# A change to a kernel

A Trainium2 kernel in raw Bass. Each change is traced through the code before it is run; then its result is given, and at the end why.

## The inputs

From the reference program:

~~~python
kernel_name = 'mk_xattn_ffn_d1_seqx_r2_876ec2'
~~~

The reference program's inputs, by name, type and shape:

~~~text
x: float32 [4, 1024, 512]
ctx_1024: float32 [4, 2048, 512]
mask_BxS_bf1: bool [4, 1024]
L0_xattn_W_q: float32 [512, 512]
L0_xattn_W_k: float32 [512, 512]
L0_xattn_W_v: float32 [512, 512]
L0_xattn_W_o: float32 [512, 512]
L0_ffn_rhs: float32 [512, 512]
~~~

## The kernel

This version passes the check below. Parts that the changes do not touch are left out, as marked.

~~~python
import math
from contextlib import ExitStack
import concourse.bass as bass
from concourse import mybir
F32, F32R, BF16, U8, I32 = mybir.dt.float32, mybir.dt.float32r, mybir.dt.bfloat16, mybir.dt.uint8, mybir.dt.int32
ALU, ACT, AX = mybir.AluOpType, mybir.ActivationFunctionType, mybir.AxisListType
B, SQ, SK, D, H = 4, 1024, 2048, 512, 16
DH = D // H
G = 4
P = 128
KC = D // P
QB = 512
KT = SK // P
STEPS = 2 * KT
LAG = 2
RING = 4
CTX_HALF = 256
ROWS = 256
EPS = 1e-5
ROUND = 1.5 * 2 ** 23
CLIP = 50.0
SAFE_NORMS = 0.0
CREDIT = 1
THIRDS = 3
BOTH = {
# ... lines 26 to 38 left out
FIRST_BATCH = {
# ... lines 40 to 43 left out
ENDING = {
# ... lines 45 to 49 left out
ENDING_LAST = {
# ... lines 51 to 72 left out
    def add(slot, *events):
        plan[slot] = list(events) + plan[slot]
# ... lines 75 to 87 left out
PIECES = "KVXQOTFNRU"
SOON = "KQXNOF"
STAGE_C = ("O", "T", "F", "orows", "load_xr", "quant", "whole", "out")
AHEAD = (("load_raw", 2), ("split", 2))
PER_BATCH = ("N", "bound", "flag")
DIRECT, DIRECT_LAST = (15,), (14, 15)
D_BANK = 6
ROW_TILES = 12
ROW_EVENTS = ("O", "norm", "quant", "whole", "T", "F", "add")
ROW_PAIRS = (
# ... lines 98 to 101 left out
ROWS_AT = {event: {row[e]: n for n, row in enumerate(ROW_PAIRS)} for e, event in enumerate(ROW_EVENTS)}
def order_of_the_bank():
    users = []
    for pair in range(G * KT):
        users += [(event, ROWS_AT[event][pair]) for event in "OTF" if pair in ROWS_AT[event]]
        if pair % (KT // 2) == 0:
            users.append(("denoms", pair // (KT // 2)))
    users.append(("denoms", 2 * G))
    return dict(zip(users[1:], users))
D_BEFORE = order_of_the_bank()
ROW_LOADS = {0: 0, 1: 5, 2: 5, 3: 5, 4: 1, 5: 1, 6: 7, 7: 7, 8: 2, 9: 2, 10: 6, 11: 6}
class Segment:
    def __init__(self, s, a, b, c, prev, batch, part):
        self.s, self.a, self.b, self.c = s, a, b, c
        self.prev = prev
        self.batch, self.part = batch, part
        self.last_a = a and batch == B - 2 and part == G - 1
        self.final = b and not a
        self.halves = [((2 * part + h) % G, part // 2) if self.final else (part, h) for h in range(2)]
        plan = {} if not a else {**(BOTH if c else FIRST_BATCH), **(ENDING_LAST if part == G - 1 else ENDING)} if b else alone(s)
        self.plan = {slot: [p for p in events if self.keeps(p)] for slot, events in plan.items()}
        self.direct = [() if not self.final else DIRECT if qb == 0 or part < G - 1 else DIRECT_LAST for qb in range(2)]
        self.added = [[kt for kt in range(KT) if kt not in steps] for steps in self.direct]
        self.adds = [len(kts) - 1 for kts in self.added]
    def keeps(self, p):
        if p[0] in STAGE_C:
            return self.c
        if p[0] in PER_BATCH:
            return self.a and self.part == G - 1
        return self.a and not (self.last_a and p in AHEAD)
    def at(self, slot):
        return self.plan.get(slot, [])
    def pieces(self, slot):
        return [p for p in self.at(slot) if p[0] in PIECES]
    def count(self, *kinds):
        return sum(p[0] in kinds and not (p[0] in "VO" and p[-1]) for slot in range(STEPS) for p in self.at(slot))
    def has(self, *event):
        return sum(p == event for slot in range(STEPS) for p in self.at(slot))
    def opens(self, p):
        return self.part == 0 and (p[0] == "Q" or p[1] == 0)
    def tiles(self):
        out = []
        for slot in range(STEPS):
            for p in self.pieces(slot):
                if p[0] not in "VO" or p[-1] == 0:
                    out.append(p[:-1] if p[0] in "VO" else p)
        return out
    def nth(self, *tile):
        ended = [p[:-1] if p[0] in "VO" else p for slot in range(STEPS) for p in self.pieces(slot) if p[0] not in "VO" or p[-1] == THIRDS - 1]
        return ended.index(tile) + 1
    def adds_to(self, qb, kt):
        return sum(self.adds[:qb]) + max(self.added[qb].index(kt), 1)
SEGMENTS = []
for rows in ([(1, 0, 0, 0, -1, c) for c in range(G)], [(1, 1, 0, int(c > 0), 0, c) for c in range(G)],
             [(1, 1, 1, 1, b, c) for b in range(1, B - 1) for c in range(G)],
             [(0, 1, 0, 1, B - 1, c) for c in range(G)], [(0, 0, 0, 1, B, G)]):
    for row in rows:
        SEGMENTS.append(Segment(len(SEGMENTS), *row))
FIRST_B, FIRST_C = (min(s for s, g in enumerate(SEGMENTS) if on(g)) for on in (lambda g: g.b, lambda g: g.c))
for before, segment in zip(SEGMENTS, SEGMENTS[1:]):
    segment.before = before
EVACUATED = {"K": "lo_done", "Q": "lo_done", "X": "lo_done", "V": "v_copied", "O": "x1_done", "T": "qT_copied", "F": "y_scaled",
             "N": "norms_read", "R": "scale_copied", "U": "rhs_copied"}
class Tile:
    def __init__(self, seg, key, bank, done, before):
        self.s, self.key, self.bank = seg.s, key, bank
        self.freed = EVACUATED[key[0]]
        self.done = done
        self.before = before
def lay_out_tiles():
    last, table, ring = {}, {}, 0
    for seg in SEGMENTS:
        done, turn = {}, 0
        for key in seg.tiles():
            if not seg.b:
                bank = ring % 7
                ring += 1
            elif seg.a and key[0] in "VO":
                bank = D_BANK
            else:
                bank = 4 + turn % 2
                turn += 1
            freed = EVACUATED[key[0]]
            done[freed] = done.get(freed, 0) + (2 if key[0] == "N" else 1)
            table[seg.s, key] = last[bank] = Tile(seg, key, bank, done[freed], last.get(bank))
    return table
TILES = lay_out_tiles()
LAST_ALONE = {this.bank: this for this in TILES.values() if not SEGMENTS[this.s].b}
LAST_BOTH = {this.bank: this for this in TILES.values() if SEGMENTS[this.s].b}
STAGED = 12
COUNTS = {
    **{f"x_loaded{n}": (lambda g, n=n: 16 * (g.has("load_x", n) + g.has("load_x", n + 2) + (g.s == 0))) for n in range(2)},
    "raw_loaded0": lambda g: 16 * g.has("load_raw", 2), "raw_loaded1": lambda g: 16 * (g.has("load_raw", 1) + (g.s == 0)),
    "orows_loaded": (0, 0, 32), "xr_loaded": (0, 0, 32),
    **{f"k_loaded{n}": (lambda g: 64 * g.b * (1 + g.final)) for n in range(4)},
    **{f"v_loaded{n}": (lambda g: 16 * g.b * (1 + g.final)) for n in range(4)},
    "q_loaded0": (0, 64, 0), "q_loaded1": (0, 64, 0),
    **{f"{part}_stored{n}": (lambda seg, n=n: 0 if not seg.a else 16 * STAGED // 4 if not seg.b else 16 * STAGED // 2 if n < 2 else 0)
       for part in ("hi", "lo") for n in range(4)},
    "v_stored": (64, 0, 0), "o_stored": (0, 64, 0), "y_stored": (0, 0, 32),
    "bound_gathered": lambda g: 16 * g.count("bound"),
    "denoms_spread": (0, 32, 0), "recips_stored": (0, 32, 0), "recips_loaded": (0, 32, 0),
    "scores_full": (0, 64, 0), "step_summed": (0, 32, 0), "acc_summed": lambda g: g.b * sum(len(steps) > 0 for steps in g.direct), "denoms_full": (0, 2, 0),
    "tile_full": lambda g: len(g.tiles()),
    "squared": lambda g: g.count("K", "Q"),
    "exp_done": (0, 64, 0), "ctx_hi_done": lambda g: g.count("split"), "hi_done": lambda g: g.count("K", "Q", "X"),
    "v_copied": lambda g: g.count("V"), "qT_copied": lambda g: g.count("T"), "scale_copied": lambda g: g.count("R"), "rhs_copied": lambda g: g.count("U"),
    "denoms_copied": (0, 2, 0), "sums_copied": (0, 2, 0),
    "norms_read": lambda g: 2 * g.count("N"), "bound_ready": lambda g: g.count("bound"), "flag_ready": lambda g: g.count("flag"),
    "add_done": lambda g: g.b * sum(g.adds), "ctx_split": lambda g: g.count("split"), "lo_done": lambda g: g.count("K", "Q", "X"),
    "recips_ready": (0, 2, 0),
    "dve_chain": lambda g: 2 * g.count("stats", "O") + 4 * g.count("quant"), "var_ready": lambda g: g.count("stats", "O"), "xn_ready": lambda g: g.count("apply"),
    "x1_done": lambda g: g.count("O"), "rounded": lambda g: g.count("quant"), "q8_ready": lambda g: g.count("whole"), "y_scaled": lambda g: g.count("F"),
    "probs_ready": (0, 64, 0), "maxed": lambda g: g.count("K", "Q"), "folded": lambda g: sum(not g.opens(p) for slot in range(STEPS) for p in g.pieces(slot) if p[0] in "KQ"),
    "rstd_ready": lambda g: g.count("stats", "O"), "y_added": lambda g: g.count("F"),
    "attn_normed": (0, 2, 0), "attn_hi": (0, 2, 0), "attn_split": (0, 2, 0),
}
class Counter:
    def __init__(self, sems, s):
        self.sems, self.s = sems, s
    def per(self, name, seg):
        if callable(COUNTS[name]):
            return COUNTS[name](seg)
        a, b, c = COUNTS[name]
        return a * seg.a + b * seg.b + c * seg.c
    def wait_alone(self, eng, name, k):
        self.wait(eng, name, k)
        eng.sem_inc(self.sems["waits_alone"], 1)
    def wait(self, eng, name, k):
        value = CREDIT + sum(self.per(name, g) for g in SEGMENTS[:self.s]) + k
        if value >= 1:
            eng.wait_ge(self.sems[name], value)
def program(nc, x, ctxT, mask, wqT, wkT, wvT, woT, rhsT, out):
    es = ExitStack()
    with es:
        def sb(name, shape, dt=F32):
            return es.enter_context(nc.sbuf_tensor(name, shape, dt))
        def pb(name, shape, dt=F32):
            return es.enter_context(nc.psum_tensor(name, shape, dt))
        def sem(name):
            return es.enter_context(nc.semaphore(name))
        k_parts = nc.dram_tensor("k_parts", (B * G, 2, P, SK), F32).ap()
        q_parts = nc.dram_tensor("q_parts", (B * G, 2, P, SQ), F32).ap()
        v_parts = nc.dram_tensor("v_parts", (B * G, P, KT, P), F32).ap()
        o_parts = nc.dram_tensor("o_parts", (B * G, 2, P, SQ), F32).ap()
        recip_row = nc.dram_tensor("recip_row", (G, QB), F32).ap()
        w_hi = {n: sb(f"w{n}_hi", [P, KC, D], F32R) for n in "qkvo"}
# ... lines 249 to 265 left out
        ctx_lo = sb("ctx_lo", [P, KC, CTX_HALF], F32R)
        stage_hi = sb("stage_hi", [P, 2, ROWS], F32R)
        stage_lo = sb("stage_lo", [P, 2, ROWS], F32R)
        v_stage = sb("v_stage", [P, D])
        row_hi = sb("row_hi", [P, KC, ROWS], F32R)
        row_lo = sb("row_lo", [P, KC, ROWS], F32R)
        x_in = sb("x_in", [P, D])
        xr = sb("xr", [P, D])
# ... lines 274 to 285 left out
        def o_split(seg, k):
            return (w_hi["k"][:, k, :], w_lo["k"][:, k, :]) if seg.final else (denoms[:, :].bitcast(F32R), sums[:, :])
# ... lines 288 to 293 left out
        norms = sb("norms", [H, 2])
        squares = sb("squares", [P, 2, ROWS], BF16)
        kmax = sb("kmax", [P, KC, P], BF16)
        qmax = sb("qmax", [P, KC, P], BF16)
# ... lines 298 to 307 left out
        def stage_of(seg, n):
            hi, lo, bufs = (stage_hi, stage_lo, 2) if seg.b else (stages_alone[:, 0], stages_alone[:, 1], 4)
            return hi[:, n % bufs, :], lo[:, n % bufs, :], n % bufs, n // bufs
        class Buffers:
            def __init__(self, seg, t):
                self.raw, self.hi, self.lo, self.x_in = raw, ctx_hi, ctx_lo, x_in[:, :]
                if not seg.b and t % 2:
                    self.raw = alone_area[:, 0:KC * CTX_HALF].rearrange("p (k t) -> p k t", k=KC)
                    self.hi, self.lo = split_alone[:, 0], split_alone[:, 1]
                    self.x_in = alone_area[:, 2 * D:3 * D]
# ... lines 318 to 321 left out
        def bank_of(seg, key):
            bank = TILES[seg.s, key].bank
            return scores[:, bank, :] if bank < 4 else tile[:, bank - 4, :]
        names = list(COUNTS)
        sems = {n: sem(n) for n in names}
# ... lines 327 to 332 left out
        CHUNKS = [slice(0, 2), slice(2, KC)]
        WIDTHS = [slice(0, P), slice(P, 2 * P), slice(2 * P, D)]
# ... lines 335 to 338 left out
        NCONST = 6
        def runs(body, between):
            for s, seg in enumerate(SEGMENTS):
                if s in (FIRST_B, FIRST_C):
                    between(Counter(sems, s))
                body(seg, Counter(sems, s))
        LAST = (B - 2) * SQ // P
        NROWS, FULL = 2 * SQ // P, ROW_TILES
# ... lines 347 to 352 left out
        def f_x1(n):
            return (xr, x_in)[n % 2][:, :] if n < FULL else acc[:, n % 4, :]
        def f_n(n):
            return (normed, v_stage)[n % 2][:, :] if n < FULL else probs[:, 0, n % 4, :]
        def f_q8(n):
            return raw[:, n % 2, :].bitcast(BF16) if n < FULL else end_bf[:, 0, n % 4, :]
        def f_qT(n):
            return (raw[:, 2 + n % 2, :].bitcast(BF16) if n < FULL else end_bf[:, 1, n % 4, :]).rearrange("p (k t) -> p k t", k=KC)
        f_hi, f_lo = (w[:, :, :].rearrange("p k t -> p (k t)")[:, 0:QB] for w in (row_hi, row_lo))
        f_names = [f"{name}{n}" for name, count in (("x_loaded", 2), ("x_last", 4), ("y_stored", 2)) for n in range(count)] + [f"rows_loaded{n}" for n in range(8)] + \
            ["o_full", "x1_done", "chain", "var_ready", "rstd_ready", "shifted", "applied", "inv_ready", "rounded", "q8_ready", "t_full", "qT_copied", "f_full",
# ... lines 364 to 366 left out
        def one(ap, n):
            return ap[:, n % 4:n % 4 + 1]
        def row_tile(seg, pair, event):
            return ROWS_AT[event].get(KT * seg.part + pair) if seg.final else None
        def score_banks(seg, slot, pair):
            if not seg.final:
                return scores[:, 2 * pair:2 * pair + 2, :]
            turn = (2 * (STEPS * seg.part + slot) + pair) % 3
            return (scores[:, 0:2, :], scores[:, 2:4, :], tile[:, 0:2, :])[turn]
        def residual(dve, link, n, src):
            if n < FULL:
                dve.wait_ge(fs[f"x_loaded{n % 2}"], 16 * (n // 2 + 1))
            else:
                dve.wait_ge(fs[f"x_last{n % 4}"], 16)
            dve.wait_ge(fs["o_full"], n + 1)
            nc.vector.scalar_tensor_tensor(f_x1(n), src, mask_f[:, LAST + n:LAST + n + 1], f_x1(n), ALU.mult, ALU.add) \
                .then_inc(fs["x1_done"], 1)
            dve.wait_ge(fs["x1_done"], n + 1)
            link(nc.vector.bn_stats(f_stats[:, n % 4, :], f_x1(n)))
            link(nc.vector.bn_aggr(f_mean_var[:, n % 4, :], f_stats[:, n % 4, :]))
            nc.vector.tensor_scalar(one(f_var, n), f_mean_var[:, n % 4, 1:2], EPS, None, ALU.add).then_inc(fs["var_ready"], 1)
        def quantise(dve, link, n):
            link(nc.vector.tensor_reduce(one(f_amax, n), f_n(n), AX.X, ALU.max, apply_absolute_value=True))
            link(nc.vector.tensor_scalar(one(f_scale, n), one(f_amax, n), 1e-12, 1.0 / 127.0, ALU.max, ALU.mult))
            nc.vector.reciprocal(one(f_inv, n), one(f_scale, n)).then_inc(fs["inv_ready"], 1)
        def scale_rows(dve, n, src):
            dve.wait_ge(fs["f_full"], n + 1)
            nc.vector.scalar_tensor_tensor(f_n(n), src, one(f_scale, n), rhs_scale[:, :], ALU.mult, ALU.mult).then_inc(fs["y_scaled"], 1)
        def whole_rows(act, n):
            act.wait_ge(fs["inv_ready"], n + 1)
            nc.scalar.activation(f_n(n), f_n(n), ACT.Identity, bias=round_up[:, 0:1], scale=one(f_inv, n)).then_inc(fs["rounded"], 1)
            act.wait_ge(fs["rounded"], n + 1)
            if 2 <= n < FULL:
                act.wait_ge(fs["t_full"], n - 1)
            nc.scalar.activation(f_q8(n), f_n(n), ACT.Copy, bias=-ROUND).then_inc(fs["q8_ready"], 1)
        def copy_turned(act, n, src):
            act.wait_ge(fs["t_full"], n + 1)
            if 2 <= n < FULL:
                act.wait_ge(fs["f_full"], n - 1)
            nc.scalar.copy(f_qT(n), src[:, 0:QB // 2].bitcast(BF16).rearrange("p (k t) -> p k t", k=KC)).then_inc(fs["qT_copied"], 1)
        def turn_rows(pe, n, dst):
            pe.wait_ge(fs["q8_ready"], n + 1)
            for kc in range(KC):
                last = nc.tensor.transpose(dst[:, 0:QB // 2].bitcast(BF16)[:, kc * P:(kc + 1) * P], f_q8(n)[:, kc * P:(kc + 1) * P], ident_bf[:, :])
            last.then_inc(fs["t_full"], 1)
        def feed_forward(pe, n, dst):
            pe.wait_ge(fs["qT_copied"], n + 1)
            for kc in range(KC):
                last = nc.tensor.matmul(dst, f_qT(n)[:, kc, :], rhs_q[:, kc, :], start=(kc == 0), stop=(kc == KC - 1))
            last.then_inc(fs["f_full"], 1)
        def power_rows(pool, n):
            pool.wait_ge(fs["var_ready"], n + 1)
            nc.gpsimd.tensor_tensor(one(f_rstd, n), one(f_var, n), minus_half[:, :], ALU.pow).then_inc(fs["rstd_ready"], 1)
        def add_rows(eng, tensor_tensor, n):
            eng.wait_ge(fs["y_scaled"], n + 1)
            tensor_tensor(f_n(n), f_n(n), f_x1(n), ALU.add).then_inc(fs["y_added"], 1)
        def load_x_rows(sp, n):
            if n >= 2:
                sp.wait_ge(fs["y_added"], n - 1)
            sp.dma_start(f_x1(n), x[LAST + n, :, :]).then_inc(fs[f"x_loaded{n % 2}"], 16)
        def store_rows(sp, n):
            if n < NROWS - 1:
                sp.wait_ge(fs["y_added"], n + 1)
            else:
                sp.wait_ge(fs["last_added"], 1)
            sp.dma_start(out[LAST + n, :, :], f_n(n)).then_inc(fs[f"y_stored{n % 2}"], 16)
        def load_o_rows(sp, block, heads, cols, done):
            j, at = (B - 2 + block // 2) * G, block % 2 * QB
            for part in range(2):
                sp.dma_start(f_rows[block][part][:, heads, cols].bitcast(F32),
                             o_parts[j + heads.start:j + heads.stop, part, :, at + cols.start:at + cols.stop].rearrange("g p t -> p g t")) \
                    .then_inc(fs[done], 16)
        def last_rows_sync(sp):
            at_end.wait_alone(sp, "denoms_full", 0)
            for n in range(FULL, NROWS):
                sp.dma_start(f_x1(n), x[LAST + n, :, :]).then_inc(fs[f"x_last{n % 4}"], 16)
            for n in range(FULL - 1, NROWS):
                store_rows(sp, n)
            for n in range(2):
                sp.wait_ge(fs[f"y_stored{n}"], 16 * NROWS // 2)
            at_end.wait_alone(sp, "y_stored", 0)
            at_end.wait_alone(sp, "o_stored", -64)
        def keep_warm(dst, count):
            for _ in range(count):
                nc.tensor.matmul(dst[:, 0:P], ident[:, :], ident[:, :], start=True, stop=True)
        def last_rows_tensor(pe):
            at_end.wait(pe, "exp_done", 0)
            def project(n, chunks, stat):
                for kc in chunks:
                    for part, w in ((0, w_hi["o"]), (1, w_hi["o"]), (0, w_lo["o"])):
                        last = nc.tensor.matmul(scores[:, n % 4, :], stat(part, kc), w[:, kc, :],
                                                start=(kc == 0 and part == 0 and w is w_hi["o"]), stop=(kc == KC - 1 and w is w_lo["o"]))
                return last
            def turn(n):
                if n >= FULL + 2:
                    pe.wait_ge(fs["qT_copied"], n - 1)
                turn_rows(pe, n, tile[:, n % 2, :])
# ... lines 464 to 481 left out
        def last_rows_scalar(act):
            for n in range(NROWS - FULL):
                act.wait_ge(fs["normed"], n + 1)
                nc.scalar.copy(f_hi[:, n * P:(n + 1) * P], sums[:, n * P:(n + 1) * P]).then_inc(fs["hi_done"], 1)
            for n in range(FULL, NROWS):
                act.wait_ge(fs["shifted"], n - FULL + 1)
                nc.scalar.activation(f_n(n), f_x1(n), ACT.Identity, bias=one(f_var, n), scale=one(f_rstd, n)).then_inc(fs["applied"], 1)
                if n > FULL:
                    copy_turned(act, n - 1, tile[:, (n - 1) % 2, :])
                whole_rows(act, n)
            copy_turned(act, NROWS - 1, tile[:, (NROWS - 1) % 2, :])
# ... lines 493 to 499 left out
            def low(n):
                dve.wait_ge(fs["hi_done"], n + 1)
                nc.vector.tensor_tensor(f_lo[:, n * P:(n + 1) * P], sums[:, n * P:(n + 1) * P], f_hi[:, n * P:(n + 1) * P].bitcast(F32), ALU.subtract) \
                    .then_inc(fs["lo_done"], 1)
# ... lines 504 to 507 left out
                if n:
                    low(n - 1)
            low(count - 1)
            for n in range(FULL, NROWS + 3):
                if n < NROWS:
                    residual(dve, link, n, scores[:, n % 4, :])
                if FULL < n <= NROWS:
                    dve.wait_ge(fs["applied"], n - FULL)
                    quantise(dve, link, n - 1)
                if n < NROWS:
                    dve.wait_ge(fs["rstd_ready"], n + 1)
                    nc.vector.tensor_scalar(one(f_var, n), one(f_rstd, n), f_mean_var[:, n % 4, 0:1], -1.0, ALU.mult, ALU.mult).then_inc(fs["shifted"], 1)
                if n >= FULL + 3:
                    scale_rows(dve, n - 3, (dsum, wsum[:, :])[n % 2])
            dve.wait_ge(fs["y_scaled"], NROWS)
            nc.vector.tensor_tensor(f_n(NROWS - 1), f_n(NROWS - 1), f_x1(NROWS - 1), ALU.add).then_inc(fs["last_added"], 1)
        def last_rows_gpsimd(pool):
            for n in range(FULL, NROWS + 2):
                if n < NROWS:
                    power_rows(pool, n)
                if n >= FULL + 3:
                    add_rows(pool, nc.gpsimd.tensor_tensor, n - 3)
        def load_k(eng, j, quarter):
            src = k_parts[j, :, :, quarter * 4 * P:(quarter + 1) * 4 * P]
            for part in range(2):
                for twice in range(2):
                    at = 64 * twice + 32 * part
                    eng.dma_start(k_stack[at:at + DH, quarter, :, :].bitcast(F32),
                                 src[part].rearrange("(h d) t -> d h t", d=DH)).then_inc(sems[f"k_loaded{quarter}"], 16)
        def load_q(eng, j, qb, half=None):
            src, at = q_parts[j, :, :, qb * QB:(qb + 1) * QB], qb if half is None else half
            for r in range(4):
                eng.dma_start(q_stack[DH * r:DH * r + DH, at, :, :].bitcast(F32),
                             src[r // 2].rearrange("(h d) t -> d h t", d=DH)).then_inc(sems[f"q_loaded{at}"], 16)
        @block.sync
        def _(sp):
            def load_weight(w, src):
                sp.dma_start(staging[w], src).then_inc(w_loaded[w], 16)
            for n, chunks in enumerate(CHUNKS):
                sp.dma_start(raw[:, chunks, :], ctxT[0, :, chunks, 0:CTX_HALF]).then_inc(first_raw[n], 16)
            sp.dma_start(staging["k"][:, :, WIDTHS[2]], wkT[:, :, WIDTHS[2]]).then_inc(first_wk[2], 16)
            for n in names:
                sp.sem_inc(sems[n], CREDIT)
            sp.sem_inc(sems["raw_loaded0"], 16)
            sp.dma_start(Buffers(SEGMENTS[0], 1).raw, ctxT[0, :, :, CTX_HALF:2 * CTX_HALF]).then_inc(sems["raw_loaded1"], 16)
            load_weight("v", wvT)
            def load_last():
                sp.dma_start(rhs_raw[:, :, :], rhsT).then_inc(rhs_loaded, 16)
                sp.dma_start(mask_u8[:, :], mask).then_inc(mask_loaded, 16)
            def load_v(j, quarter):
                sp.dma_start(v_sb[:, 4 * quarter:4 * quarter + 4, :], v_parts[j, :, 4 * quarter:4 * quarter + 4, :]) \
                    .then_inc(sems[f"v_loaded{quarter}"], 16)
            def load_orows(b, c):
                for part, dst in ((0, row_hi), (1, row_lo)):
                    sp.dma_start(dst[:, :, :].bitcast(F32),
                                 o_parts[(b - 1) * G:b * G, part, :, c * ROWS:(c + 1) * ROWS].rearrange("g p t -> p g t")) \
                        .then_inc(sems["orows_loaded"], 16)
            def all_parts_stored(ct, *others):
                for n in [f"{part}_stored{n}" for part in ("hi", "lo") for n in range(4)] + list(others):
                    ct.wait_alone(sp, n, 0)
            def chain(seg, ct, slot):
                for first, k, on in ((0, 0, seg.prev and seg.b), (KT, 1, seg.b)):
                    if not on:
                        continue
                    if slot == first + (1 if seg.final else 2):
                        ct.wait_alone(sp, "denoms_copied", k)
                        sp.dma_start(den_c[:, :], denoms[0:P:DH, :]).then_inc(sems["denoms_spread"], 16)
                    if slot == first + 4:
                        ct.wait_alone(sp, "recips_ready", k)
                        sp.dma_start(recip_row.rearrange("h (a j) -> (h a) j", j=G * QB // P), recip_c[:, :]).then_inc(sems["recips_stored"], 16)
                    if slot == first + 5:
                        ct.wait_alone(sp, "recips_stored", 16 * k)
                        sp.dma_start(denoms[:, :], recip_row[:, None, :].broadcast_to((G, DH, QB))) \
                            .then_inc(sems["recips_loaded"], 16)
                    if slot == first + 14 and not (k and seg.final and seg.part == G - 1):
                        ct.wait_alone(sp, "attn_split", k)
                        of = seg if k else seg.before
                        g, qb = of.halves[1 - k]
                        o_hi, o_lo = o_split(seg, k)
                        for part, src in ((0, o_hi.bitcast(F32)), (1, o_lo.bitcast(F32) if seg.final else o_lo)):
                            sp.dma_start(o_parts[of.batch * G + g, part, :, qb * QB:(qb + 1) * QB], src).then_inc(sems["o_stored"], 16)
            def final_steps(seg, ct):
                c = seg.part
                for slot in range(STEPS):
                    chain(seg, ct, slot)
                    half, step = divmod(slot, KT)
                    i = 2 * c + half
                    j, (j_next, qb_next) = (B - 1) * G + i % G, ((B - 1) * G + (i + 1) % G, (i + 1) // G)
                    if slot == 5 and c == 0:
                        load_o_rows(sp, 0, slice(0, G), slice(P, QB), "rows_loaded5")
                    if step == (5 if i in (0, 2 * 2 + 1) else 2):
                        if i == 0:
                            all_parts_stored(ct, "v_stored")
                        ct.wait_alone(sp, "scores_full", 2 * KT * half)
                        load_k(sp, j, 3)
                    if slot == 28 and c == 0:
                        ct.wait_alone(sp, "o_stored", 0)
                        ct.wait_alone(sp, "tile_full", 0)
                        load_o_rows(sp, 1, slice(0, G), slice(0, 2 * P), "rows_loaded1")
                    if slot == 12 and c == 1:
                        load_o_rows(sp, 1, slice(0, G), slice(2 * P, QB), "rows_loaded7")
                    if slot == 18 and c == 2:
                        ct.wait_alone(sp, "o_stored", 0)
                        sp.wait_ge(fs["o_full"], 4)
                        load_o_rows(sp, 2, slice(0, G), slice(0, 2 * P), "rows_loaded2")
                    if slot == 28 and c == 2:
                        load_o_rows(sp, 2, slice(0, G), slice(2 * P, QB), "rows_loaded6")
                    if slot == 22 and c == 3:
                        ct.wait_alone(sp, "o_stored", 0)
                        sp.wait_ge(fs["o_full"], 8)
# ... lines 618 to 636 left out
            def first_rows(seg, ct):
                ct.wait_alone(sp, "y_added", 2)
                load_x_rows(sp, 0)
                ct.wait_alone(sp, "tile_full", seg.nth("Q", 3))
                ct.wait_alone(sp, "o_stored", 32)
                load_o_rows(sp, 0, slice(0, G), slice(0, P), "rows_loaded0")
                load_x_rows(sp, 1)
            def iteration(seg, ct):
# ... lines 645 to 647 left out
                for slot in range(STEPS):
                    chain(seg, ct, slot)
                    for p in seg.at(slot):
# ... lines 651 to 659 left out
                        elif kind == "load_xr":
                            ct.wait_alone(sp, "y_added", t)
                            sp.dma_start(xr[:, :], x[(j - G) * 2 + t, :, :]).then_inc(sems["xr_loaded"], 16)
                        elif kind == "out":
                            ct.wait_alone(sp, "y_added", t + 1)
# ... lines 665 to 707 left out
                    for p in seg.pieces(slot):
# ... lines 709 to 711 left out
                        if kind in "KQ":
                            if kind == "K":
                                m, dst, width, at = p[2], k_parts, CTX_HALF, c * 2 * CTX_HALF + p[1] * CTX_HALF
                            else:
                                m, dst, width, at = p[1], q_parts, ROWS, c * ROWS
                            hi, lo, n, _ = stage_of(seg, stage)
                            for part, ready, src, stored in ((0, "hi_done", hi, f"hi_stored{n}"), (1, "lo_done", lo, f"lo_stored{n}")):
                                ct.wait_alone(sp, ready, seen_hi)
                                sp.dma_start(dst[(b + 1) * G + m, part, :, at:at + width], src.bitcast(F32)).then_inc(sems[stored], 16)
                            stage += 1
                        if kind == "V" and p[3] == THIRDS - 1:
# ... lines 723 to 740 left out
        def _(pe):
            pe.wait_ge(const_made, NCONST)
            keep_warm(wsum[:, :], 12)
            def three_passes(dst, stat, mov, third, by_chunk=False):
                (sh, sl), (mh, ml) = stat, mov
                todo = [(kc, s, m) for kc in range(KC) for s, m in ((sh, mh), (sl, mh), (sh, ml))]
                size = len(todo) // THIRDS
                lo, hi = (0, len(todo)) if third is None else (third * size, (third + 1) * size)
                for n in range(lo, hi):
                    kc, s, m = todo[n]
                    if by_chunk and n in (0, len(todo) // 2):
                        pe.wait_ge(first_ctx_split, 2 * n // len(todo) + 1)
                        pe.wait_ge(first_wk_split, 1)
                    last = nc.tensor.matmul(dst, s(kc), m(kc), start=(n == 0), stop=(n == len(todo) - 1))
                return last
            def freed(tile_before):
                Counter(sems, tile_before.s).wait(pe, tile_before.freed, tile_before.done)
            rows_x = [None]
            last_d = [None]
            def body(seg, ct):
                def scores_of(n):
                    qb, kt = divmod(n, KT)
                    if kt == 0:
                        ct.wait(pe, f"q_loaded{qb}", 64)
                    if qb == 0 and kt % 4 == 0:
                        ct.wait(pe, f"k_loaded{kt // 4}", 64)
                    for pair in range(2):
                        ct.wait(pe, "exp_done", 2 * n + pair - 1)
                        for h in (2 * pair, 2 * pair + 1):
                            last = nc.tensor.matmul(scores[:, h, :], k_stack[:, kt // 4, h, (kt % 4) * P:(kt % 4 + 1) * P],
                                                    q_stack[:, qb, h, :], start=True, stop=True)
                        last.then_inc(sems["scores_full"], 1)
# ... lines 773 to 785 left out
                def closing_denoms(n, direct):
                    ct.wait(pe, "denoms_copied", -1)
                    bank_free(("denoms", 2 * seg.part))
                    for m in direct:
                        ct.wait(pe, "exp_done", 2 * m + 2)
                        ct.wait(pe, "probs_ready", 2 * m + 2)
                        for h in range(G):
                            nc.tensor.matmul(dsum[DH * h:DH * h + DH, :], ones[:, :], probs[:, m % RING, h, :], start=(m == direct[0]), stop=False)
                    ct.wait(pe, "add_done", 0)
                    for h in range(G):
                        last = nc.tensor.matmul(dsum[DH * h:DH * h + DH, :], ones[:, :], acc[:, h, :], start=False, stop=True)
                    last.then_inc(sems["denoms_full"], 1)
# ... lines 798 to 819 left out
                def bank_free(user):
                    kind, n = D_BEFORE.get(user, ("", 0))
                    if kind == "denoms":
                        ct.wait(pe, "denoms_copied", n - 2 * seg.part)
                    elif kind:
                        pe.wait_ge(fs[{"O": "x1_done", "T": "qT_copied", "F": "y_scaled"}[kind]], n + 1)
                    elif seg.final:
                        freed(last_d[0])
                def piece(slot, p):
                    kind = p[0]
                    key = p[:-1] if kind in "VO" else p
                    this = TILES[seg.s, key]
                    dst = bank_of(seg, key)
                    third = p[-1] if kind in "VO" else None
                    if not third:
                        if this.before:
                            freed(this.before)
                        if this.bank == D_BANK:
                            if seg.b:
                                ct.wait(pe, "denoms_copied", int(slot > KT))
                            last_d[0] = this
                    ctx = Buffers(seg, p[1]) if kind in "KVX" else None
                    very_first = seg.s == 0 and p == ("K", 0, 0)
                    if seg.s == 0 and kind == "K" and p[1] == 0:
                        pe.wait_ge(first_wk_split, min(p[2] + 1, 3))
                    elif seg.s == 0 and kind in "KVQ":
                        pe.wait_ge(w_done, "KVQ".index(kind) + 1)
                    if kind == "K":
                        _, hf, m = p
                        if not very_first:
                            ct.wait(pe, "ctx_split", hf + 1)
                        cols = slice(m * P, (m + 1) * P)
                        last = three_passes(dst[:, 0:CTX_HALF],
                                            (lambda kc: w_hi["k"][:, kc, cols], lambda kc: w_lo["k"][:, kc, cols]),
                                            (lambda kc: ctx.hi[:, kc, :], lambda kc: ctx.lo[:, kc, :]), third, very_first)
                    elif kind == "V":
                        _, hf, t, _h = p
                        ct.wait(pe, "ctx_split", hf + 1)
                        rows = slice(t * P, (t + 1) * P)
                        last = three_passes(dst,
                                            (lambda kc: ctx.hi[:, kc, rows], lambda kc: ctx.lo[:, kc, rows]),
                                            (lambda kc: w_hi["v"][:, kc, :], lambda kc: w_lo["v"][:, kc, :]), third)
                    elif kind == "X":
                        ct.wait(pe, "xn_ready", p[1] + 1)
                        for kc in range(KC):
                            last = nc.tensor.transpose(dst[:, kc * P:(kc + 1) * P], ctx.x_in[:, kc * P:(kc + 1) * P], ident[:, :])
                        rows_x[0] = this
                    elif kind == "Q":
                        m = p[1]
                        freed(rows_x[0])
                        cols = slice(m * P, (m + 1) * P)
                        last = three_passes(dst[:, 0:ROWS],
                                            (lambda kc: w_hi["q"][:, kc, cols], lambda kc: w_lo["q"][:, kc, cols]),
                                            (lambda kc: row_hi[:, kc, :], lambda kc: row_lo[:, kc, :]), third)
                    elif kind == "O":
                        ct.wait(pe, "orows_loaded", 32)
                        rows = slice(p[1] * P, (p[1] + 1) * P)
                        last = three_passes(dst,
                                            (lambda kc: row_hi[:, kc, rows], lambda kc: row_lo[:, kc, rows]),
                                            (lambda kc: w_hi["o"][:, kc, :], lambda kc: w_lo["o"][:, kc, :]), third)
                    elif kind == "T":
                        ct.wait(pe, "q8_ready", p[1] + 1)
                        for kc in range(KC):
                            last = nc.tensor.transpose(dst[:, 0:QB // 2].bitcast(BF16)[:, kc * P:(kc + 1) * P],
                                                       q8[:, kc * P:(kc + 1) * P], ident_bf[:, :])
                    elif kind == "F":
                        ct.wait(pe, "qT_copied", p[1] + 1)
                        for kc in range(KC):
                            last = nc.tensor.matmul(dst, qT[:, kc, :], rhs_q[:, kc, :], start=(kc == 0), stop=(kc == KC - 1))
                    elif kind == "N":
                        ct.wait(pe, "maxed", seg.count("K", "Q"))
                        for m in range(KC):
                            nc.tensor.matmul(dst[0:H, 0:P], head_sum[:, m, :], kmax[:, m, :], start=(m == 0), stop=(m == KC - 1))
                        for m in range(KC):
                            last = nc.tensor.matmul(dst[0:H, P:2 * P], head_sum[:, m, :], qmax[:, m, :], start=(m == 0), stop=(m == KC - 1))
                    elif kind == "R":
                        pe.wait_ge(diag_ready, KC)
                        for c in range(KC):
                            last = nc.tensor.matmul(dst[:, c * P:(c + 1) * P], ones_sq, scale_diag[:, c * P:(c + 1) * P], start=True, stop=True)
                    else:
                        c = p[1]
                        pe.wait_ge(rhs8_ready, c + 1)
                        for kc in range(KC):
                            last = nc.tensor.transpose(dst[:, 0:QB // 2].bitcast(BF16)[:, kc * P:(kc + 1) * P],
                                                       rhs_q8[c][:, kc * P:(kc + 1) * P], ident_bf[:, :])
                    if third is None or third == THIRDS - 1:
                        last.then_inc(sems["tile_full"], 1)
                def final_scores(n):
                    half, kt = divmod(n, KT)
                    if kt == 0:
                        ct.wait(pe, f"q_loaded{half}", 64)
                    if kt % 4 == 0:
                        ct.wait(pe, f"k_loaded{kt // 4}", 64 * (half + 1))
                    for pair in range(2):
                        if seg.part == 0 and n == 0:
                            ct.wait(pe, "exp_done", pair - 1)
                        elif seg.part == 0 and n == 1 and pair == 0:
                            freed(LAST_BOTH[4])
                            freed(LAST_BOTH[5])
                        else:
                            ct.wait(pe, "exp_done", 2 * n + pair - 2)
                        for h in range(2):
                            last = nc.tensor.matmul(score_banks(seg, n, pair)[:, h, :], k_stack[:, kt // 4, 2 * pair + h, (kt % 4) * P:(kt % 4 + 1) * P],
                                                    q_stack[:, half, 2 * pair + h, :], start=True, stop=True)
                        last.then_inc(sems["scores_full"], 1)
                def final_rows(pair):
                    n = row_tile(seg, pair, "O")
                    if n is not None:
                        pe.wait_ge(fs[f"rows_loaded{ROW_LOADS[n]}"], 32)
# ... lines 929 to 967 left out
            def between(ct):
                if ct.s == FIRST_B:
                    for bank in range(4):
                        freed(LAST_ALONE[bank])
                    return
                pe.wait_ge(w_done, 4)
# ... lines 974 to 976 left out
        def _(act):
            def weight_hi(i, w):
                act.wait_ge(w_loaded[w], 16)
                nc.scalar.copy(w_hi[w][:, :, :], probs[:, i, :, :]).then_inc(w_hi_done, 1)
# ... lines 981 to 992 left out
            def between(ct):
                if ct.s == FIRST_B:
                    act.wait_ge(w_done, 4)
            def body(seg, ct):
# ... lines 997 to 1027 left out
                def evacuate(p):
# ... lines 1029 to 1035 left out
                    if kind in "KQ":
                        to, _, n, before = stage_of(seg, stage)
                        ct.wait(act, f"hi_stored{n}", 16 * before)
                        ct.wait(act, "lo_done", max(hi - 1, 0))
                        nc.scalar.copy(to, src[:, 0:ROWS]).then_inc(sems["hi_done"], 1)
                        ct.wait(act, "hi_done", hi + 1)
                        ct.wait(act, "maxed", stage - 1)
# ... lines 1043 to 1045 left out
                    elif kind == "X":
                        nc.scalar.copy(row_hi[:, :, p[1] % 2 * P:(p[1] % 2 + 1) * P], src.rearrange("p (k t) -> p k t", k=KC)).then_inc(sems["hi_done"], 1)
                        hi += 1
                    elif kind == "V":
# ... lines 1050 to 1059 left out
                def half_done(k):
                    if seg.final and (k or not seg.before.a):
                        ct.wait(act, "attn_split", k - 1)
                    else:
                        ct.wait(act, "o_stored", 32 * (k - 1))
                    ct.wait(act, "step_summed", KT * k)
                    nc.scalar.copy(sums[:, :], wsum[:, :]).then_inc(sems["sums_copied"], 1)
                    ct.wait(act, "denoms_full", k)
                    nc.scalar.copy(denoms[:, :], dsum).then_inc(sems["denoms_copied"], 1)
# ... lines 1069 to 1115 left out
        def _(dve):
            chain = [0]
            def link(ins):
                chain[0] += 1
                ins.then_inc(rhs_chain, 1)
                dve.wait_ge(rhs_chain, chain[0])
            rows_chain = [0]
            def link_rows(ins):
                rows_chain[0] += 1
                ins.then_inc(fs["chain"], 1)
                dve.wait_ge(fs["chain"], rows_chain[0])
# ... lines 1127 to 1134 left out
            def weight_lo(i, w):
                dve.wait_ge(w_hi_done, i + 1)
                nc.vector.tensor_tensor(w_lo[w][:, :, :], probs[:, i, :, :], w_hi[w][:, :, :].bitcast(F32), ALU.subtract).then_inc(w_done, 1)
# ... lines 1138 to 1165 left out
            def between(ct):
                if ct.s == FIRST_C:
                    dve.wait_ge(mask_done, 1)
                    ct.wait(dve, "scale_copied", 0)
            def body(seg, ct):
                links = adds = lo = stage = var = folded = 0
                def link2(ins):
                    nonlocal links
                    links += 1
                    ins.then_inc(sems["dve_chain"], 1)
                    ct.wait(dve, "dve_chain", links)
                def layer_stats(src, u):
                    nonlocal var
                    link2(nc.vector.bn_stats(stats[:, :], src))
                    dve.sem_inc(sems["waits_alone"], 1)
                    link2(nc.vector.bn_aggr(mean_var[:, u, :], stats[:, :]))
                    ct.wait(dve, "rstd_ready", var)
                    nc.vector.tensor_scalar(var_eps[:, u:u + 1], mean_var[:, u, 1:2], EPS, None, ALU.add).then_inc(sems["var_ready"], 1)
                    var += 1
                def row_work(p):
# ... lines 1186 to 1224 left out
                    if kind in "KQ":
# ... lines 1226 to 1233 left out
                        ct.wait(dve, f"lo_stored{n}", 16 * before)
                        nc.vector.tensor_tensor(to, src[:, 0:ROWS], staged_hi.bitcast(F32), ALU.subtract) \
                            .then_inc(sems["lo_done"], 1)
                        if not opens:
# ... lines 1238 to 1242 left out
                    elif kind == "X":
                        ct.wait(dve, "hi_done", lo + 1)
                        cols = slice(t % 2 * P, (t % 2 + 1) * P)
                        nc.vector.tensor_tensor(row_lo[:, :, cols], src.rearrange("p (k t) -> p k t", k=KC),
                                                row_hi[:, :, cols].bitcast(F32), ALU.subtract).then_inc(sems["lo_done"], 1)
                        lo += 1
                    elif kind == "O":
                        ct.wait(dve, "tile_full", full)
                        ct.wait(dve, "xr_loaded", 16 * (t + 1))
                        row = ((seg.batch - 1) * G + seg.part) * 2 + t
                        nc.vector.scalar_tensor_tensor(xr[:, :], src, mask_f[:, row:row + 1], xr[:, :], ALU.mult, ALU.add) \
# ... lines 1254 to 1284 left out
                def invert(even):
                    for first, k, on in ((0, 0, seg.prev and seg.b), (KT, 1, seg.b)):
                        if on and even == first + 2:
                            ct.wait(dve, "denoms_spread", 16 * k)
                            nc.vector.reciprocal(recip_c[:, :], den_c[:, :]).then_inc(sems["recips_ready"], 1)
                def product(even):
                    for first, k, on in ((0, 0, seg.prev and seg.b), (KT, 1, seg.b)):
                        if on and even == first + (6 if seg.final else 8):
                            ct.wait(dve, "recips_loaded", 16 * k)
                            ct.wait(dve, "sums_copied", k)
                            nc.vector.tensor_tensor(sums[:, :], sums[:, :], denoms[:, :], ALU.mult).then_inc(sems["attn_normed"], 1)
                def low(even):
                    for first, k, on in ((0, 0, seg.prev and seg.b), (KT, 1, seg.b)):
                        if on and even == first + 12:
                            ct.wait(dve, "attn_hi", k)
                            o_hi, o_lo = o_split(seg, k)
                            if seg.final:
                                ct.wait(dve, "o_stored", 32 * (k - 2))
                            nc.vector.tensor_tensor(o_lo, sums[:, :], o_hi.bitcast(F32), ALU.subtract).then_inc(sems["attn_split"], 1)
# ... lines 1304 to 1367 left out
                def power(u):
                    nonlocal var
                    var += 1
                    ct.wait(pool, "var_ready", var)
                    nc.gpsimd.tensor_tensor(rstd[:, u:u + 1], var_eps[:, u:u + 1], minus_half[:, :], ALU.pow).then_inc(sems["rstd_ready"], 1)
# ... lines 1373 to 1385 left out
            def body(seg, ct):
                if not seg.b:
                    iteration(seg, ct, False)
                    return
                ct.wait_alone(pool, "flag_ready", 0)
                is_safe = pool.value_load(all_safe[0:1, 0:1], min_val=0, max_val=1)
                with pool.If(is_safe == 0):
                    iteration(seg, ct, True)
                with pool.Else():
                    pool.sem_inc(sems["probs_ready"], 2 * STEPS)
                    iteration(seg, ct, False)
            runs(body, lambda ct: None)
            last_rows_gpsimd(pool)
def kernel(**inputs):
# ... lines 1400 to 1402 left out
    def chunks(w):
        return np.ascontiguousarray(w.reshape(KC, P, D).transpose(1, 0, 2))
# ... lines 1405 to 1414 left out
    args = {n: nc.dram_tensor(n, a.shape, mybir.dt.from_np(a.dtype), kind="ExternalInput").ap() for n, a in arrays.items()}
    y = nc.dram_tensor("y", (B * SQ // P, P, D), F32, kind="ExternalOutput").ap()
# ... lines 1417 to 1420 left out
~~~

## The check

Each version is built for the chip and then run in the instruction-level simulator with its race detector on. The run must end, and the outputs must be finite and agree with the reference within bounds. A version can fail by a data race, a semaphore race, a deadlock, NaN or inf, wrong values, a read of memory that it has not written, or a refusal by the build. The simulator fills memory that was never written with NaN and refuses most reads of bytes that still belong to an earlier tile.

## Change 1, to the kernel above

~~~diff
--- before.py
+++ after.py
@@ -192,7 +192,7 @@
 COUNTS = {
     **{f"x_loaded{n}": (lambda g, n=n: 16 * (g.has("load_x", n) + g.has("load_x", n + 2) + (g.s == 0))) for n in range(2)},
     "raw_loaded0": lambda g: 16 * g.has("load_raw", 2), "raw_loaded1": lambda g: 16 * (g.has("load_raw", 1) + (g.s == 0)),
-    "orows_loaded": (0, 0, 32), "xr_loaded": (0, 0, 32),
+    "orows_loaded0": (0, 0, 32), "orows_loaded1": (0, 0, 32), "xr_loaded": (0, 0, 32),
     **{f"k_loaded{n}": (lambda g: 64 * g.b * (1 + g.final)) for n in range(4)},
     **{f"v_loaded{n}": (lambda g: 16 * g.b * (1 + g.final)) for n in range(4)},
     "q_loaded0": (0, 64, 0), "q_loaded1": (0, 64, 0),
@@ -558,10 +558,11 @@
                 sp.dma_start(v_sb[:, 4 * quarter:4 * quarter + 4, :], v_parts[j, :, 4 * quarter:4 * quarter + 4, :]) \
                     .then_inc(sems[f"v_loaded{quarter}"], 16)
             def load_orows(b, c):
-                for part, dst in ((0, row_hi), (1, row_lo)):
-                    sp.dma_start(dst[:, :, :].bitcast(F32),
-                                 o_parts[(b - 1) * G:b * G, part, :, c * ROWS:(c + 1) * ROWS].rearrange("g p t -> p g t")) \
-                        .then_inc(sems["orows_loaded"], 16)
+                for t in range(ROWS // P):
+                    for part, dst in ((0, row_hi), (1, row_lo)):
+                        sp.dma_start(dst[:, :, t * P:(t + 1) * P].bitcast(F32),
+                                     o_parts[(b - 1) * G:b * G, part, :, c * ROWS + t * P:c * ROWS + (t + 1) * P].rearrange("g p t -> p g t")) \
+                            .then_inc(sems[f"orows_loaded{t}"], 16)
             def all_parts_stored(ct, *others):
                 for n in [f"{part}_stored{n}" for part in ("hi", "lo") for n in range(4)] + list(others):
                     ct.wait_alone(sp, n, 0)
@@ -872,7 +873,7 @@
                                             (lambda kc: w_hi["q"][:, kc, cols], lambda kc: w_lo["q"][:, kc, cols]),
                                             (lambda kc: row_hi[:, kc, :], lambda kc: row_lo[:, kc, :]), third)
                     elif kind == "O":
-                        ct.wait(pe, "orows_loaded", 32)
+                        ct.wait(pe, f"orows_loaded{p[1]}", 32)
                         rows = slice(p[1] * P, (p[1] + 1) * P)
                         last = three_passes(dst,
                                             (lambda kc: row_hi[:, kc, rows], lambda kc: row_lo[:, kc, rows]),
~~~

### Trace

1. The diff, hunk by hunk.
 - COUNTS: `orows_loaded` (32 per c-segment) becomes `orows_loaded0` and `orows_loaded1`, each `(0, 0, 32)`. One more semaphore is created through `names = list(COUNTS)`.
 - `load_orows`: two DMAs per call become four, over `t` in 0, 1 and the part. Each targets columns `t * P:(t + 1) * P` of `row_hi` or `row_lo`, reads 128 columns of `o_parts`, and adds 16 to `orows_loaded{t}`.
 - PE piece "O": the wait moves from `orows_loaded` to `orows_loaded{p[1]}`, still 32.

2. Semaphore creation and credit. `sems = {n: sem(n) for n in names}` makes both new names, and `for n in names: sp.sem_inc(sems[n], CREDIT)` gives each its 1. COUNTS now lists 69 entries: 68 before, plus one. The printed `fs` names add 16 indexed ones and a few dozen at most. The other printed names are a handful each. Of the 256 semaphores on the core some are reserved; part of the `fs` list is omitted, but nothing printed shows one more to be too many. No printed line still names the old `orows_loaded`.

3. Semaphore values by hand. `wait` computes CREDIT plus the sum over earlier segments plus k. There are 4 a-only segments (0–3), then 4 with a and b. Of those four, part 0 has c=0 and parts 1–3 have c=1, so FIRST_C is segment 5. Then follow 8 with a, b, c, then 4 final ones with c=0, and the closing `last_a` falls where batch is 2 and part is 3.
 - First trip, segment 5: c-total before is 0. O with p[1]=0 waits for `orows_loaded0` >= 1+0+32 = 33. The two t=0 DMAs (hi and lo) bring 1 to 33.
 - Same segment, O with p[1]=1 waits for `orows_loaded1` >= 33, met by the two t=1 DMAs.
 - Middle trip, segment 10: five c-segments precede (5 to 9), so the wait is 1+160+32 = 193 on each.

4. The last row of counts needs care: the tuples are (a, b, c, prev, batch, part). The second list is `(1, 1, 0, int(c > 0), 0, c)`, so its third field, c, is 0; `prev` is the field that varies. Step 3 is therefore corrected: segments 4–7 have c=0, FIRST_C is segment 8, and the c-segments are 8–15 (batches 1 and 2). First wait is 33 at segment 8; a middle one at segment 11 is 1+96+32 = 129; the last at segment 15 is 1+224+32 = 257. Final segments 16–19 and segment 20 add nothing. The increments per c-segment are 2 × 16 = 32 on each name, provided the `orows` event calls `load_orows` once per segment as the old count of 32 required.

5. Can a wait be met by the wrong increments? Two DMAs share one semaphore, and the Trainium skill's DMA page warns that an intermediate value says nothing about which data landed. The wait here is for the full sum of both, 32. Could the next segment's loads add early? Each would need to be issued before the current pair had completed. Sync's wait before "orows" is in omitted lines. The old semaphore had the same two-DMA sum and the same issue point. Now O1's wait guards its own pair, and PE runs it in program order before the O1 `tile_full` increment and before the next X and Q tiles which reuse these rows. Any wait protecting `row_hi` from being overwritten while O1 reads it must come after O1's matmuls, hence after O1's own wait.

6. Coverage of reads. O t reads `row_hi[:, kc, rows]` and `row_lo[:, kc, rows]` with `rows = slice(p[1] * P, (p[1] + 1) * P)`, over kc 0–3. For p[1]=0 that is columns 0–127, written by the t=0 DMAs in all four chunks of both buffers. For p[1]=1 it is 128–255, written by the t=1 DMAs. Both passes with `sl` use `row_lo`, and its load counts toward the same semaphore. No column crosses between halves.

7. Which words does each DMA fetch? The source is `c * ROWS + t * P : c * ROWS + (t + 1) * P`. At c=0: 0–127 and 128–255. At c=2: 512–639 and 640–767. At c=3: 768–895 and 896–1023, inside SQ=1024. Over g the slice `(b - 1) * G:b * G` has 4 entries. After `g p t -> p g t` the shape is [128, 4, 128], and the destination is [128, KC=4, 128]. Shapes match. The union equals the old 256 columns.

8. DMA legality. Dim 0 is partitions, stepping one row; the later dims stay inside a row. Runs are 128 × 4 = 512 bytes. Both sides are viewed as F32, so HWDGE sees no cast; the sliced-then-bitcast form also appears in `load_o_rows`. Descriptors number 512 per DMA over 16 engines, far below 65,535.

9. Did the old both-halves wait order something else? X evacuation writes `row_hi[:, :, p[1] % 2 * P : ...]` on ScalarE and `row_lo` on VectorE. If X's half 0 follows O0 only, half 0 landed before O0 began; the in-flight t=1 loads touch 128–255 alone. If half 1 were replaced before O1, O1 would lose its operand, whatever the load wait. The plan lines are omitted, but neither placement opens an overlap with a t=1 DMA except one that ruins O1 already. The later `first_rows` load waits for `tile_full` at Q 3, which lies behind the O tiles on PE's ordered queue if the plan puts them so; Q itself needs the rows overwritten after O1.

10. O thirds: the wait repeats for thirds 0, 1, 2 with the same value, so it only passes again. The DRAM side, the stores of `o_parts` of the previous batch, is guarded by sync's waits before the call, and all four DMAs follow the same program point; splitting takes no wait away. Deadlock: sync issues all four without a wait in between, so O0 cannot hold back t=1.

11. Weighing. The riskiest new access is O0 reading columns 0–127 while the t=1 loads still write 128–255 of the same buffers. It closes by the disjoint slices and by `ct.wait(pe, f"orows_loaded{p[1]}", 32)`. No fault was found in the printed lines; the remaining doubt is in the omitted plan and sync waits. The forecast is a pass.

Verdict before the run: it passes the check (chance of passing: 92 in 100).

### Result

The version passed the check.

## Why change 1 passed

A near version failed with a semaphore race:

~~~text
SemaphoreRace: PE (I-7190) waits for semaphore $104 orows_loaded >= 33, which can be met by SP (I-1278) (incremented it to 17), SP (I-1279) (incremented it to 33) and also by SP (I-1280) (incremented it to 49), SP (I-1281) (incremented it to 65): on hardware the wait may pass after either.
~~~

From that version to this one:

~~~diff
--- before.py
+++ after.py
@@ -193,5 +193,5 @@
     **{f"x_loaded{n}": (lambda g, n=n: 16 * (g.has("load_x", n) + g.has("load_x", n + 2) + (g.s == 0))) for n in range(2)},
     "raw_loaded0": lambda g: 16 * g.has("load_raw", 2), "raw_loaded1": lambda g: 16 * (g.has("load_raw", 1) + (g.s == 0)),
-    "orows_loaded": (0, 0, 64), "xr_loaded": (0, 0, 32),
+    "orows_loaded0": (0, 0, 32), "orows_loaded1": (0, 0, 32), "xr_loaded": (0, 0, 32),
     **{f"k_loaded{n}": (lambda g: 64 * g.b * (1 + g.final)) for n in range(4)},
     **{f"v_loaded{n}": (lambda g: 16 * g.b * (1 + g.final)) for n in range(4)},
@@ -563,5 +563,5 @@
                         sp.dma_start(dst[:, :, t * P:(t + 1) * P].bitcast(F32),
                                      o_parts[(b - 1) * G:b * G, part, :, c * ROWS + t * P:c * ROWS + (t + 1) * P].rearrange("g p t -> p g t")) \
-                            .then_inc(sems["orows_loaded"], 16)
+                            .then_inc(sems[f"orows_loaded{t}"], 16)
             def all_parts_stored(ct, *others):
                 for n in [f"{part}_stored{n}" for part in ("hi", "lo") for n in range(4)] + list(others):
@@ -874,5 +874,5 @@
                                             (lambda kc: row_hi[:, kc, :], lambda kc: row_lo[:, kc, :]), third)
                     elif kind == "O":
-                        ct.wait(pe, "orows_loaded", 32 * (p[1] + 1))
+                        ct.wait(pe, f"orows_loaded{p[1]}", 32)
                         rows = slice(p[1] * P, (p[1] + 1) * P)
                         last = three_passes(dst,
~~~

The easiest place to break is O tile 0, which now reads columns 0–127 of `row_hi` and `row_lo` while two more loads, for columns 128–255, may still be in flight. Sync issues all four without a wait between them. What keeps it right is `.then_inc(sems[f"orows_loaded{t}"], 16)` paired with `ct.wait(pe, f"orows_loaded{p[1]}", 32)`. In the first c-segment each semaphore starts at 1 and only its own two DMAs raise it, to 33, so 33 means both of them have landed.

The near version put all four increments on one `orows_loaded`, with the tile-0 wait still 33. Its message lists the increments to 17 and 33, then to 49 and 65, and says the wait can be met by either group. In issue order these are the t=0 pair and then the t=1 pair. The deciding rule is the message's, and the Trainium skill's DMA page agrees: engines finish independently, and a later DMA's partial increments can fill the count of an earlier one. Disjoint columns do not help there, because the wait itself could pass with columns 0–127 incomplete.

The original kernel also used one semaphore, but with two DMAs per segment and a wait for both, so no partial sum was awaited. Stale operands on a chip in the near version: not run.

The trace in hindsight. The forecast was right. Step 5 decided it, with step 6 for the columns: each O wait takes the full sum of its own pair. Step 3 is false in "parts 1–3 have c=1", "FIRST_C is segment 5" and "five c-segments precede (5 to 9), so the wait is 1+160+32 = 193". The value that varies is `prev`, FIRST_C is 8, and segment 10 has two earlier c-segments, so its wait is 1+64+32 = 97. Step 4 corrected the table. Step 6 is false in "Both passes with `sl`": one of the three products per kc uses it. Steps 5, 9 and 10 leaned on the left-out plan and sync waits for reuse of the rows and for the `o_parts` stores; the pass settles those for the simulator only.

To carry over. When a load is split so that a consumer can start on the first part, check that each partial wait can be met only by the increments it counts; if later DMAs add to the same semaphore and are ordered neither after the wait nor after those increments, the threshold does not identify which data landed.
